# A change to a kernel

A Trainium2 kernel in raw Bass for eight cores. Each change is traced through the code before it is run; then its result is given, and at the end why.

## The inputs

From the reference program:

~~~python
kernel_name = 'mk_seq_preln_d1_jaxref_4096_1f4364'
def setup_inputs(seed: int = 0):
    np.random.seed(seed)
    _w = jnp.asarray
    def _L0_attn_setup():
        import jax, jax.numpy as jnp
        import numpy as np
        BLOCK_H = 32
        BLOCK_W = 32
        N_FEAT = 4096
        K_FEAT = 4096
        key = jax.random.key(seed)
        k1, k2, k3 = jax.random.split(key, 3)
        data = jax.random.normal(k1, (4, 1024, K_FEAT), dtype=jnp.float32)
        weight = jax.random.normal(k2, (N_FEAT, K_FEAT), dtype=jnp.float32) * 0.02
        nb, kb = (N_FEAT // BLOCK_H, K_FEAT // BLOCK_W)
        block_pattern = jax.random.randint(k3, (nb, kb), 0, 2, dtype=jnp.int32)
        mask = jnp.repeat(jnp.repeat(block_pattern, BLOCK_H, axis=0), BLOCK_W, axis=1)
        return {'data': data, 'weight': weight, 'mask': mask}
    _L0_attn_in = _L0_attn_setup()
    def _L0_ffn_setup():
        import jax, jax.numpy as jnp
        import numpy as np
        R = 16
        NUM_EXPERTS = 8
        TOP_K = 2
        LORA_ALPHA = 32
        SCALING = LORA_ALPHA / R
        key = jax.random.key(seed)
        ks = jax.random.split(key, 6)
        d_in, d_out = (4096, 4096)
        x = jax.random.normal(ks[0], (4, 2048, d_in), dtype=jnp.float32)
        W_base = jax.random.normal(ks[1], (d_out, d_in), dtype=jnp.float32) * 0.02
        b_base = jax.random.normal(ks[2], (d_out,), dtype=jnp.float32) * 0.02
        W_router = jax.random.normal(ks[3], (NUM_EXPERTS, d_in), dtype=jnp.float32) * 0.01
        A = jax.random.normal(ks[4], (NUM_EXPERTS, R, d_in), dtype=jnp.float32) * 0.02
        B = jax.random.normal(ks[5], (NUM_EXPERTS, d_out, R), dtype=jnp.float32) * 0.02
        return {'x': x, 'W_base': W_base, 'b_base': b_base, 'W_router': W_router, 'A': A, 'B': B}
    _L0_ffn_in = _L0_ffn_setup()
    _d = {
        "L0_attn_data": _L0_attn_in["data"],
        "L0_attn_weight": _L0_attn_in["weight"],
        "L0_attn_mask": _L0_attn_in["mask"],
        "L0_ffn_W_base": _L0_ffn_in["W_base"],
        "L0_ffn_b_base": _L0_ffn_in["b_base"],
        "L0_ffn_W_router": _L0_ffn_in["W_router"],
        "L0_ffn_A": _L0_ffn_in["A"],
        "L0_ffn_B": _L0_ffn_in["B"],
    }
    _x0 = _d["L0_attn_data"]
    _d["L0_attn_data"] = jax.random.normal(jax.random.fold_in(jax.random.key(seed), 1), (2, 4096, 4096), dtype=_x0.dtype)
    del _x0
    return _d
~~~

## The kernel

This version passes the check below. Lines that stand in the diff are not repeated here, as marked.

~~~python
import numpy as np
import ml_dtypes
import concourse.bass as bass
import concourse.mybir as mybir
from concourse.bass_utils import run_bass_kernel_spmd
F32 = mybir.dt.float32
BF16 = mybir.dt.bfloat16
I32 = mybir.dt.int32
AF = mybir.ActivationFunctionType
ALU = mybir.AluOpType
AX = mybir.AxisListType
D = 4096
NT = 32
T = 1024
TC = T + 2
PC = 342
N_CORES = 8
# ... lines 18 to 24 stand in the diff
    w1_in = nc.dram_tensor("w1_in", [NT, 128, D], F32, kind="ExternalInput").ap()
    mk_in = nc.dram_tensor("mk_in", [NT, 128, D], I32, kind="ExternalInput").ap()
    w2_in = nc.dram_tensor("w2_in", [NT, 128, D], F32, kind="ExternalInput").ap()
    a_in = nc.dram_tensor("a_in", [128, D], F32, kind="ExternalInput").ap()
    b_in = nc.dram_tensor("b_in", [128, D], F32, kind="ExternalInput").ap()
    cst_in = nc.dram_tensor("cst_in", [128, 580], F32, kind="ExternalInput").ap()
    yt_out = nc.dram_tensor("yt_out", [NT, 128, T], F32, kind="ExternalOutput").ap()
    from contextlib import ExitStack
    with ExitStack() as ctx:
        e = ctx.enter_context
        X = e(nc.sbuf_tensor([128, NT, TC], BF16))
        X1 = e(nc.sbuf_tensor([128, NT, TC], BF16))
        W = e(nc.sbuf_tensor([128, NWB, D], BF16))
        MK = e(nc.sbuf_tensor([128, 2, D], BF16))
        ms = e(nc.sbuf_tensor([128, 2, 128], BF16))
        mb = e(nc.sbuf_tensor([128, 2, 128], BF16))
        rbc = e(nc.sbuf_tensor([128, TC], F32))
        nbc = e(nc.sbuf_tensor([128, TC], F32))
        tt_ = e(nc.sbuf_tensor([128, TC], F32))
        uu_ = e(nc.sbuf_tensor([128, TC], F32))
        sq = e(nc.sbuf_tensor([128, 2, T], BF16))
        cst = e(nc.sbuf_tensor([128, 580], F32))
        wrs = e(nc.sbuf_tensor([128, NT, 32], BF16))
        onesb = e(nc.sbuf_tensor([128, 128], BF16))
        onesf = e(nc.sbuf_tensor([128, 128], F32))
        idb = e(nc.sbuf_tensor([128, 128], BF16))
        bdb = e(nc.sbuf_tensor([128, 128], BF16))
        pickb = e(nc.sbuf_tensor([128, 16], BF16))
        q32 = e(nc.sbuf_tensor([128, 16], F32))
        qr = e(nc.sbuf_tensor([128, 16], F32))
        q3 = e(nc.sbuf_tensor([128, 48], BF16))
        r3b = e(nc.sbuf_tensor([128, 128], BF16))
        eps = e(nc.sbuf_tensor([128, 1], F32))
        wsum = e(nc.sbuf_tensor([128, 8], F32))
        crb = e(nc.sbuf_tensor([128, 8], F32))
        ltok = e(nc.sbuf_tensor([128, 80], F32))
        tok = e(nc.sbuf_tensor([128, 64], F32))
        rt = e(nc.sbuf_tensor([128, 10, 64], F32))
        psl = [e(nc.psum_tensor(f"pslot{i}", [128, 1536], F32)) for i in range(2)]
        pS = e(nc.psum_tensor("pstat", [128, 512], F32))
        pM = e(nc.psum_tensor("pmisc", [128, 512], F32))
        x1flat = X1[:].rearrange("p a c -> p (a c)")
        xflat = X[:].rearrange("p a c -> p (a c)")
# ... lines 68 to 73 stand in the diff
        bp = xflat[:, 8192:8192 + D]
        hw = xflat[:, 12288:12288 + TC]
        cexp = xflat[:, 13824:13824 + T]
        yst = [xflat[:, 16384 + 2048 * i:16384 + 2048 * (i + 1)].bitcast(F32) for i in range(NST)]
        mean_t = tok[:, 0:8]
        rstd_t = q32[:, 8:16]
        nmean_t = q32[:, 0:8]
        var_t = tok[:, 24:32]
        sd_t = tok[:, 32:40]
        m2_t = tok[:, 40:48]
        mx_t = tok[:, 48:56]
        sc_t = tok[:, 56:64]
        sWr = e(nc.semaphore("bias_and_router_weights_landed"))
        sCst = e(nc.semaphore("consts_landed"))
# ... lines 88 to 94 stand in the diff
        sRed = e(nc.semaphore("mask_tile_summed"))
        sBd = e(nc.semaphore("mask_blocks_summed"))
        sMk = e(nc.semaphore("weight_tile_masked"))
        sMq = e(nc.semaphore("weight_quarter_masked"))
        sSq = e(nc.semaphore("x_squares_ready"))
        sS1 = e(nc.semaphore("x_stats_matmuls_done"))
        sSc = e(nc.semaphore("stats_copied"))
        sLt = e(nc.semaphore("stats_turned"))
        sVr = e(nc.semaphore("variance_ready"))
        sSd = e(nc.semaphore("deviation_ready"))
        sSp = e(nc.semaphore("factors_split"))
        sFl = e(nc.semaphore("factors_flipped"))
        sRt = e(nc.semaphore("factor_rows_ready"))
        sBc = e(nc.semaphore("broadcast_matmuls_done"))
        sCa = e(nc.semaphore("broadcast_copied"))
        sP = e(nc.semaphore("first_product_tile_done"))
        sEv = e(nc.semaphore("first_product_psum_free"))
        sX1 = e(nc.semaphore("x1_tile_ready"))
        sQ1 = e(nc.semaphore("x1_squares_ready"))
        sS2 = e(nc.semaphore("x1_stats_matmuls_done"))
        sA = e(nc.semaphore("lora_a_done"))
        sAe = e(nc.semaphore("lora_a_psum_free"))
        sDf = e(nc.semaphore("router_difference_ready"))
        sEx = e(nc.semaphore("router_exp_ready"))
        sCx = e(nc.semaphore("combine_spread"))
        sCm = e(nc.semaphore("combine_turned"))
        sHw = e(nc.semaphore("lora_hw_ready"))
        sF = e(nc.semaphore("second_product_tile_done"))
        sFe = e(nc.semaphore("second_product_psum_free"))
        sY = e(nc.semaphore("out_tile_ready"))
        sSt = [e(nc.semaphore(f"out_slot{i}_stored")) for i in range(NST)]
        def piece(slot, c):
            return psl[slot][:, 512 * c:512 * c + PC]
        def pieces3(slot):
            return psl[slot][:].rearrange("p (b c) -> p b c", c=512)[:, :, 0:PC]
        def as3(ap):
            return ap.rearrange("p (b c) -> p b c", c=PC)
# ... lines 132 to 141 stand in the diff
                y.dma_start(yt_out[n], yst[n % NST][:, 0:T]).then_inc(sSt[n % NST], 16)
            last = NT - 1
            for i, (lo, hi) in enumerate(((684, 1024), (0, 342), (342, 684))):
                y.wait_ge(sY, last + 1 + i)
                y.dma_start(yt_out[last][:, lo:hi], yst[last % NST][:, lo:hi]).then_inc(sSt[last % NST], 16)
            for i in range(NST):
                y.wait_ge(sSt[i], 16 * (NT // NST + (2 if i == last % NST else 0)))
# ... lines 149 to 156 stand in the diff
                g.dma_start(W[:, n % NWB, :], w1_in[n], max_dma_last_dim=8192).then_inc(sW[n % NWB], 16)
# ... lines 158 to 180 stand in the diff
                i = NT + 1 + n
                if i - NWB < NT:
                    g.wait_ge(sP, i - NWB + 1)
                elif i - NWB == NT:
                    g.wait_ge(sA, 1)
                else:
                    g.wait_ge(sF, i - NWB - NT)
                g.dma_start(W[:, i % NWB, :], w2_in[n], max_dma_last_dim=8192).then_inc(sW[i % NWB], 16)
                if n == 2:
                    g.wait_ge(sP, NT)
                    g.dma_start(bp, b_in, max_dma_last_dim=8192).then_inc(sBp, 16)
        def prog_scalar(a):
            for kt in range(NT):
                a.wait_ge(sX[kt // 2], 16)
                if kt >= 2:
                    a.wait_ge(sS1, kt - 1)
# ... lines 197 to 220 stand in the diff
            a.wait_ge(sDf, 1)
            a.activation(rt[:, 5, :], rt[:, 4, :], AF.Exp).then_inc(sEx, 1)
            copy_factors(1)
        def prog_vector(v):
            dv = 0
            def own(ins):
                nonlocal dv
# ... lines 228 to 262 stand in the diff
                                mb[:, n % 2, :].rearrange("p (k j) -> p k j", j=4).unsqueeze(2)
                                .broadcast_to([128, NT, 32, 4]),
                                op=ALU.mult).then_inc(sMk, 1)
            def variance(r):
# ... lines 267 to 273 stand in the diff
                v.tensor_tensor(var_t, lt3[:, :, 9], m2_t, op=ALU.subtract).then_inc(sVr, 1)
            def factors(r):
                v.wait_ge(sSd, r + 1)
                own(v.reciprocal(rstd_t, sd_t))
                own(v.tensor_single_scalar(nmean_t, mean_t, -1.0, op=ALU.mult))
                own(v.tensor_copy(q3[:, 0:16], q32[:]))
                own(v.tensor_tensor(qr[:], q32[:], q3[:, 0:16], op=ALU.subtract))
                own(v.tensor_copy(q3[:, 16:32], qr[:]))
                own(v.tensor_tensor(qr[:], qr[:], q3[:, 16:32], op=ALU.subtract))
# ... lines 283 to 298 stand in the diff
            v.memset(onesb[:], 1.0)
            v.memset(wrs[:], 1.0)
# ... lines 301 to 308 stand in the diff
            v.tensor_copy(pickb[:], pick)
# ... lines 310 to 345 stand in the diff
            def r3(i):
                return rt[:, i, :].rearrange("p (t c) -> p t c", c=8)
            def over_e(ap):
                return ap.unsqueeze(2).broadcast_to([128, 8, 8])
            own(v.tensor_tensor(r3(0), crb[:].unsqueeze(1).broadcast_to([128, 8, 8]), over_e(mean_t), op=ALU.mult))
            own(v.tensor_tensor(r3(1), lt3[:, :, 0:8], r3(0), op=ALU.subtract))
            own(v.tensor_tensor(r3(2), r3(1), over_e(rstd_t), op=ALU.mult))
            own(v.tensor_reduce(mx_t, r3(2), axis=AX.X, op=ALU.max))
            v.tensor_tensor(r3(4), r3(2), over_e(mx_t), op=ALU.subtract).then_inc(sDf, 1)
            own(v.tensor_tensor(r3(3), r3(2), over_e(mx_t), op=ALU.is_equal))
            own(v.scalar_tensor_tensor(rt[:, 6, :], rt[:, 3, :], -1e30, rt[:, 2, :], op0=ALU.mult, op1=ALU.add))
            own(v.tensor_reduce(m2_t, r3(6), axis=AX.X, op=ALU.max))
            own(v.tensor_tensor(r3(7), r3(6), over_e(m2_t), op=ALU.is_equal))
            own(v.tensor_tensor(r3(8), r3(3), r3(7), op=ALU.add))
            factor_rows(1)
            v.wait_ge(sEx, 1)
            own(v.tensor_tensor(r3(9), r3(5), r3(8), op=ALU.mult))
            own(v.tensor_reduce(sc_t, r3(9), axis=AX.X, op=ALU.add))
            own(v.reciprocal(var_t, sc_t))
            own(v.scalar_tensor_tensor(sc_t, var_t, 2.0, sd_t, op0=ALU.mult, op1=ALU.mult))
            own(v.tensor_tensor(r3(0), r3(9), over_e(sc_t), op=ALU.mult))
            v.tensor_copy(cexp.rearrange("p (t c r) -> p t c r", c=8, r=16),
                          r3(0).unsqueeze(3).broadcast_to([128, 8, 8, 16])).then_inc(sCx, 1)
            v.wait_ge(sA, 1)
            v.wait_ge(sCa, 8)
            v.scalar_tensor_tensor(as3(tt_[:]), as3(nbc[:]), colsum(0), pieces3(0),
                                   op0=ALU.mult, op1=ALU.add).then_inc(sAe, 1)
            v.wait_ge(sAe, 1)
            own(v.tensor_tensor(uu_[:, 0:T], tt_[:, 0:T], rbc[:, 0:T], op=ALU.mult))
            v.memset(hw[:, T:TC], 0.0)
            v.wait_ge(sCm, 1)
            v.tensor_tensor(hw[:, 0:512], uu_[:, 0:512], pS[:], op=ALU.mult)
            v.tensor_tensor(hw[:, 512:T], uu_[:, 512:T], pM[:], op=ALU.mult).then_inc(sHw, 1)
            for n in range(NT - 1):
                slot = (n + 1) % 2
                v.wait_ge(sF, n + 1)
                if n >= 1:
                    v.wait_ge(sY, n)
                else:
                    v.wait_ge(sHw, 1)
                v.scalar_tensor_tensor(as3(tt_[:]), as3(nbc[:]), colsum(slot), pieces3(slot),
                                       op0=ALU.mult, op1=ALU.add).then_inc(sFe, 1)
                v.wait_ge(sFe, n + 1)
                own(v.tensor_tensor(uu_[:, 0:T], tt_[:, 0:T], rbc[:, 0:T], op=ALU.mult))
                if n >= NST:
                    v.wait_ge(sSt[n % NST], 16 * (n // NST))
                v.scalar_tensor_tensor(yst[n % NST][:, 0:T], uu_[:, 0:T], bias[:, n:n + 1], X1[:, n, 0:T],
                                       op0=ALU.add, op1=ALU.add).then_inc(sY, 1)
            n = NT - 1
            slot = (n + 1) % 2
            v.wait_ge(sSt[n % NST], 16 * (n // NST))
            v.wait_ge(sF, NT)
            v.wait_ge(sY, n)
            for i, (c, lo, hi) in enumerate(((2, 684, 1024), (0, 0, 342), (1, 342, 684))):
                v.wait_ge(sF, NT + i)
                if i == 0:
                    own(v.tensor_copy(qr[:, 0:1], colsum(slot)))
                own(v.scalar_tensor_tensor(tt_[:, lo:hi], nbc[:, lo:hi], qr[:, 0:1], piece(slot, c)[:, 0:hi - lo],
                                           op0=ALU.mult, op1=ALU.add))
                own(v.tensor_tensor(uu_[:, lo:hi], tt_[:, lo:hi], rbc[:, lo:hi], op=ALU.mult))
                v.scalar_tensor_tensor(yst[n % NST][:, lo:hi], uu_[:, lo:hi], bias[:, n:n + 1], X1[:, n, lo:hi],
                                       op0=ALU.add, op1=ALU.add).then_inc(sY, 1)
        def prog_tensor(t):
            def lhs(i, kt):
                return W[:, i % NWB, 128 * kt:128 * (kt + 1)]
            def mm3(slot, i, kt, src, start, stop):
                for c in range(3):
# ... lines 413 to 440 stand in the diff
                                   start=(b == 0), stop=(b == 3), skip_group_check=True)
# ... lines 442 to 449 stand in the diff
                for h, bank in ((0, pS), (1, pM)):
                    if s == 1:
                        t.wait_ge(sCa, 4 * r + h + 1)
                    for b in range(4):
                        i = 8 * s + 4 * h + b
                        ins = t.matmul(bank[:, 128 * b:128 * (b + 1)], pickb[0:48, i:i + 1].broadcast_to([48, 128]),
                                       r3b[0:48, :], start=(b == 0), stop=(b == 3), skip_group_check=True)
                    ins.then_inc(sBc, 1)
# ... lines 458 to 519 stand in the diff
            for n in range(NT):
                i = NT + 1 + n
                slot = (n + 1) % 2
                t.wait_ge(sW[i % NWB], w_landed(i))
                if n == 0:
                    t.wait_ge(sEv, NT)
                elif n == 1:
                    t.wait_ge(sAe, 1)
                    t.wait_ge(sCx, 1)
                    t.wait_ge(sCa, 8)
                    for tt in range(8):
                        bank = pS if tt < 4 else pM
                        ins = t.matmul(bank[:, 128 * (tt % 4):128 * (tt % 4 + 1)], cexp[:, 128 * tt:128 * (tt + 1)],
                                       idb[:], start=(tt % 4 == 0), stop=(tt % 4 == 3), skip_group_check=True)
                    ins.then_inc(sCm, 1)
                else:
                    t.wait_ge(sFe, n - 1)
                def lora_b(m, c):
                    return t.matmul(piece((m + 1) % 2, c), bp[:, 128 * m:128 * (m + 1)],
                                    hw[:, PC * c:PC * (c + 1)], start=False, stop=True, skip_group_check=True)
                if n < NT - 1:
                    for kt in range(NT):
                        mm3(slot, i, kt, X1, kt == 0, False)
                        if n == 0 and kt == 3:
                            flip(1)
                        if n == 0 and kt == 8:
                            broadcast(1, 0)
                        if n == 0 and kt == 13:
                            broadcast(1, 1)
                        if n == 1 and kt == 20:
                            t.wait_ge(sBp, 16)
                            t.wait_ge(sHw, 1)
                            for c in range(3):
                                ins = lora_b(0, c)
                            ins.then_inc(sF, 1)
                    if n >= 1:
                        for c in range(3):
                            ins = lora_b(n, c)
                        ins.then_inc(sF, 1)
                else:
                    for c in (2, 0, 1):
                        for kt in range(NT):
                            t.matmul(piece(slot, c), lhs(i, kt), X1[:, kt, PC * c:PC * (c + 1)],
                                     start=(kt == 0), stop=False, skip_group_check=True)
                        lora_b(n, c).then_inc(sF, 1)
        with nc.Block() as blk:
            @blk.gpsimd
            def _(g):
                prog_pool(g)
            @blk.sync
            def _(s):
                prog_sync(s)
            @blk.vector
            def _(v):
                prog_vector(v)
            @blk.scalar
            def _(a):
                prog_scalar(a)
            @blk.tensor
            def _(t):
                prog_tensor(t)
    return nc
def _turn_features(m):
    return m.reshape(NT, 4, 32, -1).transpose(0, 2, 1, 3).reshape(D, -1)
def _lay_square(w):
    wt = _turn_features(_turn_features(w).T)
    return np.ascontiguousarray(
        wt.reshape(NT, 128, NT, 128).transpose(2, 1, 0, 3)).reshape(NT, 128, D)
# ... lines 588 to 594 stand in the diff
    bd = (p[:, None] % 4 == p[None, :] % 4).astype(np.float32)
    sel = np.zeros((128, 2, 10), dtype=np.float32)
    for h in range(2):
        for c in range(8):
            sel[32 * h + c, h, c] = 1.0
        sel[32 * h + 8, h, 8] = 1.0 / D
        sel[64 + 32 * h + 8, h, 9] = 1.0 / D
    pick = np.zeros((128, 16), dtype=np.float32)
    for k in range(48):
        pick[k, k % 16] = 1.0
    return bd, idf, sel.reshape(128, 20), pick
def kernel(L0_attn_data, L0_attn_weight, L0_attn_mask, L0_ffn_W_base,
           L0_ffn_b_base, L0_ffn_W_router, L0_ffn_A, L0_ffn_B):
    x2d = np.asarray(L0_attn_data, dtype=np.float32).reshape(8192, D)
    consts = _consts()
    a_t = _turn_features(np.asarray(L0_ffn_A, dtype=np.float32).reshape(128, D).T)
    b_t = _turn_features(np.asarray(L0_ffn_B, dtype=np.float32).transpose(1, 0, 2).reshape(D, 128))
    r_t = _turn_features(np.asarray(L0_ffn_W_router, dtype=np.float32).T)
    bias = _turn_features(np.asarray(L0_ffn_b_base, dtype=np.float32).reshape(D, 1))
    shared = dict(
        w1_in=_lay_square(np.asarray(L0_attn_weight, dtype=np.float32)),
        mk_in=_lay_mask(np.asarray(L0_attn_mask, dtype=np.int32)),
        w2_in=_lay_square(np.asarray(L0_ffn_W_base, dtype=np.float32)),
        a_in=np.ascontiguousarray(a_t.reshape(NT, 128, 128).transpose(1, 0, 2)).reshape(128, D),
        b_in=np.ascontiguousarray(b_t.T),
        cst_in=np.concatenate(consts + (bias.reshape(NT, 128).T,
                                        r_t.reshape(NT, 128, 8).transpose(1, 0, 2).reshape(128, NT * 8)), axis=1))
    nc = build_core_program()
    in_maps = []
    for c in range(N_CORES):
        m = dict(shared)
        m["xt_in"] = np.ascontiguousarray(_turn_features(x2d[T * c:T * (c + 1), :].T)).reshape(NT, 128, T)
        in_maps.append(m)
    res = run_bass_kernel_spmd(nc, in_maps, core_ids=list(range(N_CORES)))
    out = np.empty((N_CORES * T, D), dtype=np.float32)
    for c, r in enumerate(res.results):
        yt = np.asarray(r["yt_out"]).reshape(NT, 32, 4, T).transpose(0, 2, 1, 3).reshape(D, T)
        out[T * c:T * (c + 1)] = yt.T
    return out.reshape(2, 4096, 4096)
~~~

## The check

Each version is built for the chip and then run in the instruction-level simulator with its race detector on. The run must end, and the outputs must be finite and agree with the reference within bounds. A version can fail by a data race, a semaphore race, a deadlock, NaN or inf, wrong values, a read of memory that it has not written, or a refusal by the build. The simulator fills memory that was never written with NaN and refuses most reads of bytes that still belong to an earlier tile.

## Change 1, to the kernel above

~~~diff
--- before.py
+++ after.py
@@ -18,7 +18,12 @@
 NWB = 4
 NXC = 16
 NST = 4
-NXM = 12
+NXA = 6
+NQ = 8
+ORDER = [2, 3, 4, 5, 0, 6, 1] + list(range(7, NT))
+MASK_PARTS = ((2, 0, 1), (2, 1, 2), (2, 2, 4), (3, 0, 2), (3, 2, 4), (4, 0, 2), (4, 2, 4))
+PART_AT = {(2, 4): 1, (2, 13): 2, (2, 28): 3, (3, 10): 4, (3, 27): 5, (4, 6): 6}
+STATS_AT = {5: 0, 7: 2, 9: 4, 11: 6, 12: 8, **{n: n - 3 for n in range(13, NT, 2)}}
 def build_core_program():
     nc = bass.Bass("TRN2", target_bir_lowering=False, dynamic_dma_scratch_size=16384)
     xt_in = nc.dram_tensor("xt_in", [NT, 128, T], F32, kind="ExternalInput").ap()
@@ -68,6 +73,7 @@
         ln2f = xflat[:, 0:8192].bitcast(F32)
         ln1f = x1flat[:, 16 * TC:16 * TC + 1024].bitcast(F32)
         ssb = [ln1f[:, 0:512], ln2f[:, 0:512]]
+        raw = [x1flat[:, (17 + 2 * i) * TC:(19 + 2 * i) * TC].bitcast(F32) for i in range(2)]
         bdf, idf = cst[:, 0:128], cst[:, 128:256]
         sel, pick = cst[:, 256:276], cst[:, 276:292]
         bias, wr32 = cst[:, 292:324], cst[:, 324:580]
@@ -88,7 +94,8 @@
         sX = [e(nc.semaphore(f"x_chunk{c}_landed")) for c in range(NXC)]
         sM = [e(nc.semaphore(f"mask_slot{i}_landed")) for i in range(2)]
         sW = [e(nc.semaphore(f"weight_slot{i}_landed")) for i in range(NWB)]
-        sWq = [[e(nc.semaphore(f"weight_tile{n}_quarter{q}_landed")) for q in range(4)] for n in (1, 2)]
+        sMp = {(n, q): e(nc.semaphore(f"mask_tile{n}_part{q}_landed")) for n, q, _ in MASK_PARTS}
+        sWq = [[e(nc.semaphore(f"weight_tile{n}_quarter{q}_landed")) for q in range(4)] for n in range(1, NQ + 1)]
         sBp = e(nc.semaphore("lora_b_landed"))
         sIni = e(nc.semaphore("vector_constants_ready"))
         sDv = e(nc.semaphore("vector_own_chain"))
@@ -132,10 +139,14 @@
         def colsum(slot):
             return psl[slot][:, 1024 + 340:1024 + 341]
         def w_landed(i):
-            return 16 * (i // NWB + (0 if i % NWB in (1, 2) else 1))
+            return 16 * (i // NWB - 1 if i > NQ else 1)
+        def m_landed(n):
+            return 16 * (n // 2 + 1 if n < 2 else n // 2 - 1 if n % 2 == 0 else n // 2)
+        def parts_summed(n):
+            return {0: 1, 1: 2, 2: 5, 3: 7, 4: 9}[n] if n < 5 else n + 5
         def prog_sync(y):
             y.dma_start(cst[:, 0:292], cst_in[:, 0:292]).then_inc(sCst, 16)
-            y.wait_ge(sMq, 5)
+            y.wait_ge(sMq, 9)
             y.dma_start(cst[:, 292:580], cst_in[:, 292:580]).then_inc(sWr, 16)
             for n in range(NT - 1):
                 y.wait_ge(sY, n + 1)
@@ -149,8 +160,12 @@
         def prog_pool(g):
             def load_mask(n):
                 if n >= 2:
-                    g.wait_ge(sRed, n - 1)
+                    g.wait_ge(sRed, parts_summed(n - 2))
                 g.dma_start(MK[:, n % 2, :], mk_in[n], max_dma_last_dim=8192).then_inc(sM[n % 2], 16)
+            def load_mask_part(n, q0, q1):
+                g.wait_ge(sRed, parts_summed(n - 2))
+                cols = slice(1024 * q0, 1024 * q1)
+                g.dma_start(MK[:, n % 2, cols], mk_in[n, :, cols], max_dma_last_dim=8192).then_inc(sMp[n, q0], 16)
             def load_w1(n):
                 if n >= NWB:
                     g.wait_ge(sP, n - NWB + 1)
@@ -158,23 +173,30 @@
             def load_x(c):
                 g.dma_start(X[:, 2 * c:2 * c + 2, 0:T], xt_in[2 * c:2 * c + 2].rearrange("a p t -> p a t"),
                             max_dma_last_dim=8192).then_inc(sX[c], 16)
-            def load_quarters(n):
-                for q in range(4):
-                    g.dma_start(W[:, n, 1024 * q:1024 * (q + 1)], w1_in[n, :, 1024 * q:1024 * (q + 1)],
+            def load_quarters(n, quarters):
+                if n >= NWB:
+                    g.wait_ge(sP, n - NWB + 1)
+                for q in quarters:
+                    cols = slice(1024 * q, 1024 * (q + 1))
+                    g.dma_start(W[:, n % NWB, cols], w1_in[n, :, cols],
                                 max_dma_last_dim=8192).then_inc(sWq[n - 1][q], 16)
             load_mask(0)
             load_w1(0)
-            for c in range(NXM):
+            for c in range(NXA):
                 load_x(c)
             load_mask(1)
-            for c in range(NXM, NXC):
+            load_quarters(1, range(4))
+            for c in range(NXA, NXC):
                 load_x(c)
-            load_quarters(1)
-            load_mask(2)
-            load_quarters(2)
-            for n in range(3, NT):
+            for n, q0, q1 in MASK_PARTS:
+                load_mask_part(n, q0, q1)
+                load_quarters(n, range(q0, q1))
+            for n in range(5, NT):
                 load_mask(n)
-                load_w1(n)
+                if n <= NQ:
+                    load_quarters(n, range(4))
+                else:
+                    load_w1(n)
             g.wait_ge(sP, NT - NWB + 1)
             g.dma_start(W[:, NT % NWB, :], a_in, max_dma_last_dim=8192).then_inc(sW[NT % NWB], 16)
             for n in range(NT):
@@ -197,24 +219,30 @@
                 a.activation(sq[:, kt % 2, :], X[:, kt, 0:T], AF.Square).then_inc(sSq, 1)
             def sums_out(r):
                 a.activation(ssb[r], pS[:], AF.Copy).then_inc(sSc, 1)
+            def set_aside(n):
+                a.wait_ge(sP, n + 1)
+                a.activation(as3(raw[n]), pieces3(n), AF.Copy).then_inc(sEv, 1)
             def deviation(r):
                 a.wait_ge(sVr, r + 1)
                 a.activation(sd_t, var_t, AF.Sqrt, bias=eps[:]).then_inc(sSd, 1)
             def copy_factors(r):
-                for i, (bc, bank) in enumerate(((nbc, pS), (nbc, pM), (rbc, pS), (rbc, pM))):
+                for i, bc in enumerate((nbc, nbc, rbc, rbc)):
+                    bank = pS if r == 0 or i % 2 == 0 else pM
                     a.wait_ge(sBc, 4 * r + i + 1)
                     a.activation(bc[:, 512 * (i % 2):512 * (i % 2 + 1)], bank[:], AF.Copy).then_inc(sCa, 1)
             a.wait_ge(sS1, NT)
             sums_out(0)
+            set_aside(0)
             deviation(0)
+            set_aside(1)
             copy_factors(0)
-            for n in range(NT):
-                a.wait_ge(sX1, n + 1)
-                if n < 2:
+            for i, n in enumerate(ORDER):
+                a.wait_ge(sX1, i + 1)
+                if i < 2:
                     a.wait_ge(sS1, NT)
                 else:
-                    a.wait_ge(sS2, 2 * (n // 2))
-                a.activation(sq[:, n % 2, :], X1[:, n, 0:T], AF.Square).then_inc(sQ1, 1)
+                    a.wait_ge(sS2, 2 * (i // 2))
+                a.activation(sq[:, i % 2, :], X1[:, n, 0:T], AF.Square).then_inc(sQ1, 1)
             a.wait_ge(sS2, NT)
             sums_out(1)
             deviation(1)
@@ -228,35 +256,47 @@
                 ins.then_inc(sDv, 1)
                 dv += 1
                 v.wait_ge(sDv, dv)
+            def add_rows(n, q0, q1):
+                m = MK[:, n % 2, 1024 * q0:1024 * q1].rearrange("p (q c) -> p q c", c=1024)
+                for w in (512, 256, 128, 64):
+                    own(v.tensor_tensor(m[:, :, 0:w], m[:, :, 0:w], m[:, :, w:2 * w], op=ALU.add))
+                if n >= 2:
+                    v.wait_ge(sBd, parts_summed(n - 2))
+                v.tensor_tensor(ms[:, n % 2, 32 * q0:32 * q1].rearrange("p (q c) -> p q c", c=32),
+                                m[:, :, 0:32], m[:, :, 32:64], op=ALU.add).then_inc(sRed, 1)
             def reduce_mask(n):
-                m = MK[:, n % 2, :]
-                v.wait_ge(sM[n % 2], 16 * (n // 2 + 1))
-                own(v.tensor_tensor(m[:, 0:2048], m[:, 0:2048], m[:, 2048:4096], op=ALU.add))
-                own(v.tensor_tensor(m[:, 0:1024], m[:, 0:1024], m[:, 1024:2048], op=ALU.add))
-                own(v.tensor_tensor(m[:, 0:512], m[:, 0:512], m[:, 512:1024], op=ALU.add))
-                own(v.tensor_tensor(m[:, 0:256], m[:, 0:256], m[:, 256:512], op=ALU.add))
-                if n >= 2:
-                    v.wait_ge(sBd, n - 1)
-                v.tensor_tensor(ms[:, n % 2, :], m[:, 0:128], m[:, 128:256], op=ALU.add).then_inc(sRed, 1)
-            def compare_quarters(n):
-                v.wait_ge(sBd, n + 1)
+                v.wait_ge(sM[n % 2], m_landed(n))
+                add_rows(n, 0, 4)
+            def reduce_part(part):
+                n, q0, q1 = MASK_PARTS[part]
+                v.wait_ge(sMp[n, q0], 16)
+                add_rows(n, q0, q1)
+            def compare_all(n):
+                v.wait_ge(sBd, parts_summed(n))
                 if n == 2:
                     v.wait_ge(sMk, 1)
+                elif 3 <= n <= NQ + 2:
+                    v.wait_ge(sMq, 4 * (n - 2))
+                elif n > NQ + 2:
+                    v.wait_ge(sMk, n - NQ - 1)
                 own(v.tensor_single_scalar(mb[:, n % 2, :], pM[:, 0:128], 0.0, op=ALU.is_gt))
+            def compare_part(part):
+                n, q0, q1 = MASK_PARTS[part]
+                v.wait_ge(sBd, 3 + part)
+                if n == 2:
+                    v.wait_ge(sMk, 1)
+                else:
+                    v.wait_ge(sMq, 4 * (n - 2))
+                own(v.tensor_single_scalar(mb[:, n % 2, 32 * q0:32 * q1], pM[:, 32 * q0:32 * q1], 0.0, op=ALU.is_gt))
             def mask_quarters(n, quarters):
                 mbn = mb[:, n % 2, :].rearrange("p (k j) -> p k j", j=4)
                 for q in quarters:
                     v.wait_ge(sWq[n - 1][q], 16)
-                    w4 = W[:, n, 1024 * q:1024 * (q + 1)].rearrange("p (k r j) -> p k r j", k=8, j=4)
+                    w4 = W[:, n % NWB, 1024 * q:1024 * (q + 1)].rearrange("p (k r j) -> p k r j", k=8, j=4)
                     v.tensor_tensor(w4, w4, mbn[:, 8 * q:8 * (q + 1)].unsqueeze(2).broadcast_to([128, 8, 32, 4]),
                                     op=ALU.mult).then_inc(sMq, 1)
             def mask_weights(n):
-                v.wait_ge(sBd, n + 1)
-                if n in (3, 4):
-                    v.wait_ge(sMq, 4 * (n - 2))
-                elif n >= 5:
-                    v.wait_ge(sMk, n - 3)
-                own(v.tensor_single_scalar(mb[:, n % 2, :], pM[:, 0:128], 0.0, op=ALU.is_gt))
+                compare_all(n)
                 v.wait_ge(sW[n % NWB], w_landed(n))
                 w4 = W[:, n % NWB, :].rearrange("p (k r j) -> p k r j", k=NT, j=4)
                 v.tensor_tensor(w4, w4,
@@ -267,7 +307,7 @@
                 v.wait_ge(sLt, r + 1)
                 if r == 1:
                     own(v.tensor_copy(crb[:], pM[:, 128:136]))
-                own(v.tensor_copy(ltok[:], pM[:, 0:80]))
+                own(v.tensor_copy(ltok[:], (pS if r == 0 else pM)[:, 0:80]))
                 lt3 = ltok[:].rearrange("p (t c) -> p t c", c=10)
                 own(v.tensor_copy(mean_t, lt3[:, :, 8]))
                 own(v.tensor_tensor(m2_t, mean_t, mean_t, op=ALU.mult))
@@ -283,16 +323,23 @@
                 v.tensor_copy(q3[:, 32:48], qr[:]).then_inc(sSp, 1)
             def factor_rows(r):
                 v.wait_ge(sFl, r + 1)
-                v.tensor_copy(r3b[0:48, :], pM[0:48, 256:384]).then_inc(sRt, 1)
+                v.tensor_copy(r3b[0:48, :], (pS if r == 0 else pM)[0:48, 256:384]).then_inc(sRt, 1)
             def evict1_psum(n):
                 slot = n % 2
-                v.wait_ge(sP, n + 1)
-                if n >= 1:
-                    v.wait_ge(sX1, n)
-                v.scalar_tensor_tensor(as3(tt_[:]), as3(nbc[:]), colsum(slot), pieces3(slot),
-                                       op0=ALU.mult, op1=ALU.add).then_inc(sEv, 1)
+                i = ORDER.index(n)
+                if i >= 1:
+                    v.wait_ge(sX1, i)
+                if n < 2:
+                    v.wait_ge(sEv, n + 1)
+                    own(v.scalar_tensor_tensor(tt_[:, 0:T], nbc[:, 0:T], raw[n][:, T:T + 1], raw[n][:, 0:T],
+                                               op0=ALU.mult, op1=ALU.add))
+                else:
+                    v.wait_ge(sP, n + 1)
+                    v.scalar_tensor_tensor(as3(tt_[:]), as3(nbc[:]), colsum(slot), pieces3(slot),
+                                           op0=ALU.mult, op1=ALU.add).then_inc(sEv, 1)
             def evict1_sum(n):
-                v.wait_ge(sEv, n + 1)
+                if n >= 2:
+                    v.wait_ge(sEv, n + 1)
                 own(v.tensor_tensor(uu_[:, 0:T], tt_[:, 0:T], rbc[:, 0:T], op=ALU.mult))
                 v.tensor_tensor(X1[:, n, 0:T], uu_[:, 0:T], X[:, n, 0:T], op=ALU.add).then_inc(sX1, 1)
             v.memset(onesf[:], 1.0)
@@ -301,8 +348,7 @@
             v.memset(eps[:], 1e-5)
             v.memset(rbc[:], 0.0)
             v.memset(nbc[:], 0.0)
-            v.memset(X[:, :, T:TC], 1.0)
-            own(v.memset(X1[:, :, T:TC], 1.0))
+            own(v.memset(X[:, :, T:TC], 1.0))
             v.wait_ge(sCst, 16)
             v.tensor_copy(bdb[:], bdf).then_inc(sIni, 1)
             v.tensor_copy(idb[:], idf)
@@ -310,36 +356,58 @@
             reduce_mask(0)
             mask_weights(0)
             reduce_mask(1)
-            compare_quarters(1)
-            mask_quarters(1, (0, 1))
+            compare_all(1)
+            mask_quarters(1, range(4))
+            reduce_part(0)
             variance(0)
-            mask_quarters(1, (2, 3))
+            compare_part(0)
+            mask_quarters(2, (0,))
+            reduce_part(1)
+            compare_part(1)
+            mask_quarters(2, (1,))
+            reduce_part(2)
+            compare_part(2)
+            mask_quarters(2, (2, 3))
             factors(0)
+            reduce_part(3)
+            compare_part(3)
+            mask_quarters(3, (0, 1))
             factor_rows(0)
-            reduce_mask(2)
+            reduce_part(4)
+            compare_part(4)
+            mask_quarters(3, (2, 3))
             v.wait_ge(sCa, 2)
-            evict1_psum(0)
-            compare_quarters(2)
-            mask_quarters(2, (0, 1, 2, 3))
+            evict1_psum(2)
             v.wait_ge(sCa, 4)
-            evict1_sum(0)
-            reduce_mask(3)
-            evict1_psum(1)
-            mask_weights(3)
-            evict1_sum(1)
+            evict1_sum(2)
+            reduce_part(5)
+            compare_part(5)
+            mask_quarters(4, (0, 1))
+            reduce_part(6)
+            compare_part(6)
+            mask_quarters(4, (2, 3))
+            evict1_psum(3)
+            evict1_sum(3)
             v.wait_ge(sWr, 16)
             own(v.tensor_copy(wrs[:, :, 0:8], wr32.rearrange("p (k c) -> p k c", c=8)))
             v.tensor_reduce(wsum[:], wrs[:, :, 0:8].rearrange("p k c -> p c k"), axis=AX.X,
                             op=ALU.add).then_inc(sIni, 1)
-            reduce_mask(4)
-            for n in range(3, NT + 1):
-                if n >= 3:
-                    evict1_psum(n - 1)
-                    evict1_sum(n - 1)
-                if n + 1 < NT:
-                    mask_weights(n + 1)
-                if n + 2 < NT:
-                    reduce_mask(n + 2)
+            for n in range(5, NT + 1):
+                if n < NT:
+                    reduce_mask(n)
+                if n <= NQ:
+                    compare_all(n)
+                    mask_quarters(n, range(4))
+                elif n < NT:
+                    mask_weights(n)
+                evict1_psum(n - 1)
+                evict1_sum(n - 1)
+                if n in (6, 7):
+                    evict1_psum(n - 6)
+                    evict1_sum(n - 6)
+                if n == 7:
+                    v.wait_ge(sX1, 7)
+                    v.memset(X1[:, :, T:TC], 1.0).then_inc(sIni, 1)
             variance(1)
             factors(1)
             lt3 = ltok[:].rearrange("p (t c) -> p t c", c=10)
@@ -413,28 +481,39 @@
                     ins = t.matmul(piece(slot, c), lhs(i, kt), src[:, kt, PC * c:PC * (c + 1)],
                                    start=start, stop=stop, skip_group_check=True)
                 return ins
-            def block_sums(n):
-                t.wait_ge(sRed, n + 1)
+            def sum_blocks(n, q0, q1):
                 if n == 1:
                     t.wait_ge(sMk, 1)
-                elif n in (2, 3):
+                elif 2 <= n <= NQ + 1:
                     t.wait_ge(sMq, 4 * (n - 1))
-                elif n >= 4:
-                    t.wait_ge(sMk, n - 2)
-                t.matmul(pM[:, 0:128], bdb[:], ms[:, n % 2, :],
+                elif n > NQ + 1:
+                    t.wait_ge(sMk, n - NQ)
+                t.matmul(pM[:, 32 * q0:32 * q1], bdb[:], ms[:, n % 2, 32 * q0:32 * q1],
                          start=True, stop=True, skip_group_check=True).then_inc(sBd, 1)
+            def block_sums(n):
+                t.wait_ge(sRed, parts_summed(n))
+                sum_blocks(n, 0, 4)
+            def block_sums_part(part):
+                n, q0, q1 = MASK_PARTS[part]
+                t.wait_ge(sRed, 3 + part)
+                sum_blocks(n, q0, q1)
             def stat4(lw, src, b, kt, first, last):
                 for q in range(4):
                     mov = src[:, kt, 512 * q:512 * (q + 1)] if q < 2 else sq[:, b, 512 * (q - 2):512 * (q - 1)]
                     ins = t.matmul(pS[32 * q:32 * (q + 1), :], lw if q < 2 else onesb[:, 0:32], mov,
                                    start=first, stop=last, skip_group_check=True)
                 return ins
+            def stat_pair(i):
+                for j in (i, i + 1):
+                    m = ORDER[j]
+                    t.wait_ge(sQ1, j + 1)
+                    stat4(wrs[:, m, :], X1, j % 2, m, j == 0, j == NT - 1).then_inc(sS2, 1)
             def keep_busy(count):
                 for _ in range(count):
-                    t.matmul(psl[1][:, 0:512], bdb[:], X[:, 0, 0:512], start=True, stop=True, skip_group_check=True)
+                    t.matmul(pM[:, 128:512], bdb[:], X[:, 0, 0:384], start=True, stop=True, skip_group_check=True)
             def turn_stats(r):
                 t.wait_ge(sSc, r + 1)
-                lt = pM[:, 0:80].rearrange("p (h b c) -> p h b c", h=2, c=10)
+                lt = (pS if r == 0 else pM)[:, 0:80].rearrange("p (h b c) -> p h b c", h=2, c=10)
                 for b in range(4):
                     ins = t.matmul(lt[:, :, b, :], ssb[r][:, 128 * b:128 * (b + 1)],
                                    sel.rearrange("p (h c) -> p h c", c=10),
@@ -442,8 +521,18 @@
                 ins.then_inc(sLt, 1)
             def flip(r):
                 t.wait_ge(sSp, r + 1)
-                t.matmul(pM[0:48, 256:384], q3[:, 0:48], idb[:], start=True, stop=True,
+                t.matmul((pS if r == 0 else pM)[0:48, 256:384], q3[:, 0:48], idb[:], start=True, stop=True,
                          skip_group_check=True).then_inc(sFl, 1)
+            def broadcast_first(i):
+                if i == 0:
+                    t.wait_ge(sRt, 1)
+                else:
+                    t.wait_ge(sCa, i)
+                for b in range(4):
+                    j = 4 * i + b
+                    ins = t.matmul(pS[:, 128 * b:128 * (b + 1)], pickb[0:48, j:j + 1].broadcast_to([48, 128]),
+                                   r3b[0:48, :], start=(b == 0), stop=(b == 3), skip_group_check=True)
+                ins.then_inc(sBc, 1)
             def broadcast(r, s):
                 if s == 0:
                     t.wait_ge(sRt, r + 1)
@@ -458,62 +547,65 @@
             t.wait_ge(sIni, 1)
             block_sums(0)
             t.wait_ge(sMk, 1)
+            def early_tile(n, kt):
+                if n == 1 and kt % 8 == 0:
+                    t.wait_ge(sMq, kt // 8 + 1)
+                ins = mm3(n, n, kt, X, kt == 0, kt == NT - 1)
+                if kt == NT - 1:
+                    ins.then_inc(sP, 1)
             for c in range(NXC):
                 t.wait_ge(sX[c], 16)
                 for kt in (2 * c, 2 * c + 1):
-                    ins = mm3(0, 0, kt, X, kt == 0, kt == NT - 1)
-                if c == NXC - 1:
-                    ins.then_inc(sP, 1)
-                if c == NXM + 2:
+                    early_tile(0, kt)
+                if c == NXA + 3:
                     block_sums(1)
+                if c == NXA + 4:
+                    for kt in range(2 * c):
+                        early_tile(1, kt)
+                if c >= NXA + 4:
+                    for kt in (2 * c, 2 * c + 1):
+                        early_tile(1, kt)
                 for kt in (2 * c, 2 * c + 1):
                     t.wait_ge(sSq, kt + 1)
                     stat4(onesb[:, 0:32], X, kt % 2, kt, kt == 0, kt == NT - 1).then_inc(sS1, 1)
-                if NXM <= c < NXC - 1:
-                    keep_busy(5)
-            for n in range(1, NT):
+            keep_busy(3)
+            turn_stats(0)
+            block_sums_part(0)
+            keep_busy(10)
+            for n in range(2, NT):
                 slot = n % 2
-                if n >= 3:
-                    t.wait_ge(sMk, n - 1)
-                if n >= 2:
-                    t.wait_ge(sEv, n - 1)
+                if n > NQ:
+                    t.wait_ge(sMk, n - NQ + 1)
+                t.wait_ge(sEv, n - 1)
                 for kt in range(NT):
-                    if n < 3 and kt % 8 == 0:
+                    if n <= NQ and kt % 8 == 0:
                         t.wait_ge(sMq, 4 * (n - 1) + kt // 8 + 1)
                     ins = mm3(slot, n, kt, X, kt == 0, kt == NT - 1)
-                    if n == 1 and kt == 3:
-                        turn_stats(0)
-                    if n == 1 and kt == 16:
+                    if (n, kt) in PART_AT:
+                        block_sums_part(PART_AT[n, kt])
+                    if n == 2 and kt == 30:
                         flip(0)
-                    if n == 1 and kt == 19:
-                        broadcast(0, 0)
-                    if n == 1 and kt == 22:
-                        broadcast(0, 1)
-                    if n == 1 and kt == 25:
-                        t.wait_ge(sCa, 4)
-                        block_sums(2)
-                    if n >= 2 and n + 1 < NT and kt == (25 if n == 2 else 22 if n < 7 else 8):
+                    if n == 3 and kt in (3, 7, 13, 16):
+                        broadcast_first((3, 7, 13, 16).index(kt))
+                    if 4 <= n < NT - 1 and kt == {4: 28, 5: 26, 6: 26, 7: 26}.get(n, 20):
                         block_sums(n + 1)
-                    if n >= 3 and n % 2 == 1 and kt == 20:
-                        if n == 3:
+                    if n in STATS_AT and kt == 23:
+                        if n == 5:
                             t.wait_ge(sIni, 2)
-                        for m in (n - 3, n - 2):
-                            t.wait_ge(sQ1, m + 1)
-                            stat4(wrs[:, m, :], X1, m % 2, m, m == 0, False).then_inc(sS2, 1)
+                            t.wait_ge(sCa, 4)
+                        stat_pair(STATS_AT[n])
                 ins.then_inc(sP, 1)
             t.wait_ge(sW[NT % NWB], w_landed(NT))
             t.wait_ge(sEv, NT - 1)
+            t.wait_ge(sIni, 3)
             for kt in range(NT):
                 if kt == NT - 1:
                     t.wait_ge(sX1, NT)
                 ins = mm3(0, NT, kt, X1, kt == 0, kt == NT - 1)
                 if kt == 1:
-                    t.wait_ge(sIni, 2)
                     t.matmul(pM[:, 128:136], onesf[:], wsum[:], start=True, stop=True, skip_group_check=True)
                 if kt == 14:
-                    for m in (NT - 2, NT - 1):
-                        t.wait_ge(sQ1, m + 1)
-                        stat4(wrs[:, m, :], X1, m % 2, m, False, m == NT - 1).then_inc(sS2, 1)
+                    stat_pair(NT - 2)
                 if kt == 19:
                     turn_stats(1)
             ins.then_inc(sA, 1)
@@ -588,7 +680,7 @@
 def _lay_mask(m):
     mt = _turn_features(m.T)
     return np.ascontiguousarray(
-        mt.reshape(NT, 128, NT, 4, 32).transpose(2, 1, 4, 0, 3)).reshape(NT, 128, D)
+        mt.reshape(4, NT // 4, 128, NT, 4, 32).transpose(3, 2, 0, 5, 1, 4)).reshape(NT, 128, D)
 def _consts():
     p = np.arange(128)
     idf = np.eye(128, dtype=np.float32)
~~~

### Trace

1. Hunks, in diff order.
- Constants: `NXM` gives way to `NXA`, `NQ = 8`, `ORDER`, `MASK_PARTS`, `PART_AT`, `STATS_AT`.
- `raw[0]`, `raw[1]`: fp32 views over X1 tiles 17-18 and 19-20.
- Semaphores: `sMp` per mask part; `sWq` for tiles 1 to 8.
- Count helpers `w_landed`, `m_landed`, `parts_summed`; the sync queue waits `sMq` 9.
- Pool: mask parts and quarter loads in a new order.
- Scalar: `set_aside` drains psl into `raw` and raises `sEv`; the first-round broadcasts all use pS.
- Vector: part-wise mask sums and compares; tiles 0 and 1 evicted late; the X1 ones columns set at n = 7.
- Tensor: tile 1 starts inside the X loop; part-wise block sums; `keep_busy` now writes `pM[:, 128:512]`; first-round stats, flip and broadcast in pS.
- Host: `_lay_mask` regroups columns by quarter.

2. Mask layout. The new transpose gives n, p, q, r, k8, j, so the column is 1024q + 32r + 4·k8 + j. `add_rows` folds 512, 256, 128, 64 and then 32, which sums the 32 values of r into ms column 32q + 4·k8 + j = 4·kt + j. `mbn` reads the same index, and `compare_part` uses the same 32-column ranges. The values agree.

3. Landing counts. Full mask loads reach slot 0 for tiles 0, 6, 8 and slot 1 for 1, 5, 7. `m_landed` gives 16 for 0 and 1, 32 for 5 and 6, 48 for 7 and 8, which matches. `w_landed`: slot 0 has full loads of 0 and then 12, so 12 needs 16·(3−1) = 32; slot 1's first full load is 9, needing 16; tile 13 needs 32. All match. `sRed` runs 1, 2, 3-5, 6-7, 8-9, 10, and `parts_summed` says 1, 2, 5, 7, 9, n + 5. A refill of MK therefore waits for its last reader.

4. Does `sEv`, now raised by two engines, stay ordered? Scalar raises 1 and 2 in `set_aside`. Vector's first increment is in `evict1_psum(2)`, behind `v.wait_ge(sCa, 2)`. `copy_factors(0)` follows `set_aside(1)` on Scalar, whose queue is strict FIFO. Value 3 thus comes after 2, and Tensor's `sEv >= n - 1` waits mean what they say.

5. `raw` and the ones columns. Column T of `raw[n]` is 684 + 340 = 1024, the column-sum position, and fp32 starts of 17·2052 bytes and up are 4-byte aligned. `set_aside` writes each view before `v.wait_ge(sEv, n + 1)`. The evict order is 2, 3, 4, then 5, 0, then 6, 1, then 7, which is `ORDER`. Tile 1 ends at `sX1` 7, and only then are the X1 ones columns set over what `raw` covered. The final product waits `sIni` 3: increments come from `bdb`, `wsum` and this memset. X1 tile 17 is written far later. No unwritten read appears.

6. Is there a cycle? Tile 2, kt 8 needs `sMq` 6; part 1 is summed at kt 4. Kt 16 needs 7; part 2 is at kt 13. `factors(0)` needs `sSd`, whose ACTIVATE precedes `set_aside(1)`. Part 3 at (2,28) waits `sRed` 6, after `factors(0)`. In tile 3, kt 16 needs `sMq` 11 and part 4 is at kt 10; its reduction stands behind `factor_rows(0)`, served by the flip at (2,30). `sCa` 4 needs the broadcast at kt 16. In tile 5, `stat_pair(0)` needs tiles 2 and 3. Tile 31 takes positions 28 and 29, both evicted by then. The chain advances.

7. First-round use of pS. `turn_stats(0)` follows `sums_out(0)` through `sSc`. `flip(0)` follows variance's copy through `sSp`. `broadcast_first(0)` follows `factor_rows` through `sRt`, and each later one waits for the preceding `sCa`. X1 stats wait `sCa` 4. Nothing on pS is left open.

8. Bank pM, part compares. `compare_part(p)` runs after `sBd >= 3 + p`. The next `block_sums_part` waits `sRed >= 4 + p`, raised by a Vector reduction issued behind the finished compare (`own`). Block sum against compare is ordered.

9. Bank pM, `keep_busy`. It formerly wrote psl[1]; tile 1 now fills that slot, so the dummy products write `pM[:, 128:512]`. For `keep_busy(3)`: the last pM reader before it is `compare_all(1)`. `early_tile(1, kt)` waits `sMq` 1 to 4, which Vector raises after that compare, so this call closes.

10. `keep_busy(10)`. Tensor order: `turn_stats(0)`, `block_sums_part(0)`, `keep_busy(10)`. Vector order: `reduce_part(0)`, `variance(0)`, `compare_part(0)`. The compare waits `v.wait_ge(sBd, 3 + part)`, value 3, raised by the block-sum matmul, and `sMk` 1, long met. It then reads `pM[:, 0:32]` on 128 partitions. The ten matmuls sit directly behind that block-sum matmul with no wait in between. Is any edge present from the compare back to them? Their only operands are `bdb` and X, and the loop itself contains no `wait_ge`. The next Tensor wait tied to Vector is after them, `sEv` and `sMq` 5 at tile 2. No edge exists.

11. Do they meet in time? `sLt` is raised just before the block sum, so variance's few small Vector operations run while the dummies stream. Ten 384-column products last about 1.6 µs warm and twice that cold, while variance's five small operations need roughly a microsecond. Should `sRed` 3 come late, the block sum and variance still start together. The compare falls inside the dummies. Columns 0-31 and 128-511 are disjoint, so the values survive in a plain memory, but the Trainium skill's PSUM page states that a TensorE write and a VectorE read of one bank and quadrant collide even at disjoint columns, and that hardware does not arbitrate. All four quadrants are shared.

12. Weighing. Counts, layout, order and initialisation close. What stays open is the PE write in `keep_busy(10)` against Vector's read in `compare_part(0)`, unordered on every schedule and likely overlapping. Disjoint columns leave some doubt whether the check objects. The forecast is a PSUM bank conflict in pM.

Verdict before the run: it fails with a data race (chance of passing: 23 in 100).

### Result

The version failed with a data race.

~~~text
PsumBankConflict: PSUM bank conflict (core 0): DVE READ(pmisc) and the earlier PE WRITE(pmisc) both use PSUM bank 7, partitions 0-31, and nothing orders them: the earlier instruction is PE instruction #340 and engine DVE is only synchronized with PE instructions through #330.
Prior Instruction I-2264 :  PE Matmult out=[dt.float32@pmisc_set+128:[[512, 128], [1, 384]]] in=[dt.bfloat16@X_43_set:[[32832, 128], [1, 384]], dt.bfloat16@bdb_59_set:[[128, 128], [1, 128]]] start_tensor_calc=True stop_tensor_calc=True tile_size=(128, 128) tile_position=(0, 0) 
Current Instruction I-461 : DVE TensorScalarPtr out=[dt.bfloat16@mb_48_set:[[256, 128], [1, 32]]] in=[dt.float32@pmisc_set:[[512, 128], [1, 32]], 0] op0=AluOpType.is_gt reverse0=False op1=AluOpType.bypass reverse1=False apply_transpose=False is_tensor_scalar_addr=False is_scalar_tensor_tensor=False is_tensor_tensor_scan=False negate_second_output=False  update:S[vector_own_chain]++1
~~~

## Trying a fix

Step 10 already found this fault: PE #331 to #340 are likely the ten matmuls of `keep_busy(10)`, I-2264 the last of them, and #330 the block sum that `sBd` 3 covers. I-461 is `compare_part(0)`. Issuing the dummies before that block sum puts them inside its count.

~~~diff
--- before.py
+++ after.py
@@ -571,6 +571,6 @@
             keep_busy(3)
             turn_stats(0)
+            keep_busy(10)
             block_sums_part(0)
-            keep_busy(10)
             for n in range(2, NT):
                 slot = n % 2
~~~

The dummies now stand after the `sMq` 4 wait, which follows `compare_all(1)`, and before the matmul that raises `sBd` 3, so both pM readers are ordered against them. Later block sums wait for `sRed` counts raised behind the previous compare. No count changes, and the dummies wait for nothing, so no cycle arises. The remaining risk is a second fault in the many other changed hunks; the recount of `sEv`, `sP`, `sMq` and pS found none. Chance of passing: 86 in 100.

The patched version passed the check.

The run confirms that issuing `keep_busy(10)` before `block_sums_part(0)` cures the conflict under the check; the patched version was not run on a chip. The "likely" in the try can go: counted in the printed code, the block sum is the 330th matmul. No wait is added, but `compare_part(0)` can no longer overlap the dummies, which now all precede its block sum. No other call needs mending. No run tested the other hunks one by one.

## Why change 1 failed

A count raised by a matmul orders a reader after that matmul and the matmuls issued earlier, not after those issued behind it; matmuls issued behind it that write the reader's PSUM bank and quadrants need an edge of their own, back from the reader or forward to it. Before the change the dummies wrote `psl[1]`, away from the bank of the mask compares.

A run on the chip would be harmed if the accesses overlap in time: the Trainium skill's PSUM page states that a TensorE write and a VectorE read of one bank and quadrant collide at disjoint columns too, without arbitration.

The trace in hindsight. Step 10 decided it: the ten matmuls follow the block sum with no wait, and no edge leads back from the compare.

Step 10 is false on one point: at tile 2 the `sEv` wait is for 1, which ScalarE raises in `set_aside(0)`, so of the two waits named only `sMq` 5 is tied to VectorE. Step 11 is false in one number: `variance(0)` runs four operations, not five, because the copy into `crb` is made only when `r == 1`. Neither slip changes the forecast. Step 5's byte starts are right: X1 is bf16 with 1026 columns, so a tile is 2052 bytes, and 17·2052 and 19·2052 are both multiples of 4.

Step 11's overlap times are estimates, not run. The result settles step 12's doubt: the check objects to disjoint columns of one bank. Step 9's closure holds in the patched version, which keeps `keep_busy(3)` on pM and passes; the same waits on `sMq` now also order the ten dummies after `compare_all(1)`.

To carry over. When filler matmuls are moved to another PSUM bank, list every other engine's access to that bank in the 32-partition quadrants that the filler writes, whatever its columns, and find the wait that orders each before or after the filler.
